# A change to a kernel

A Trainium2 kernel in Tile. Each change is traced through the code before it is run; then its result is given, and at the end why.

## The inputs

From the reference program:

~~~python
kernel_name = 'mk_conv_attn_hybrid_d4_conv_nchw128_5daa79'
~~~

The reference program's inputs, by name, type and shape:

~~~text
x: float32 [4, 128, 48, 48]
L0_conv_ln1_g: float32 [128]
L0_conv_ln1_b: float32 [128]
L0_conv_in_proj_w: float32 [512, 128]
L0_conv_conv_w: float32 [256, 1, 3, 3]
L0_conv_conv_b: float32 [256]
L0_conv_x_proj_w: float32 [4, 40, 256]
L0_conv_dt_w: float32 [4, 256, 8]
L0_conv_dt_b: float32 [4, 256]
L0_conv_A_logs: float32 [4, 256, 16]
L0_conv_Ds: float32 [4, 256]
L0_conv_outn_g: float32 [256]
L0_conv_outn_b: float32 [256]
L0_conv_out_proj_w: float32 [128, 256]
L1_conv_w_off: float32 [27, 128, 3, 3]
L1_conv_b_off: float32 [27]
L1_conv_weight: float32 [128, 128, 3, 3]
L1_conv_gamma: float32 [128]
L1_conv_beta: float32 [128]
L1_conv_run_mean: float32 [128]
L1_conv_run_var: float32 [128]
L2_attn_tok_W: float32 [128, 128]
L2_attn_tok_b: float32 [128]
L2_attn_ln1_g: float32 [8, 128]
L2_attn_ln1_b: float32 [8, 128]
L2_attn_Wq: float32 [8, 128, 128]
L2_attn_bq: float32 [8, 128]
L2_attn_Wk: float32 [8, 128, 128]
L2_attn_bk: float32 [8, 128]
L2_attn_Wv: float32 [8, 128, 128]
L2_attn_bv: float32 [8, 128]
L2_attn_Wo: float32 [8, 128, 128]
L2_attn_bo: float32 [8, 128]
L2_attn_ln2_g: float32 [8, 128]
L2_attn_ln2_b: float32 [8, 128]
L2_attn_W1: float32 [8, 128, 512]
L2_attn_b1: float32 [8, 512]
L2_attn_W2: float32 [8, 512, 128]
L2_attn_b2: float32 [8, 128]
L2_attn_proj: float32 [8, 44, 16]
L2_attn_enc_lin_W: float32 [128, 10]
L2_attn_enc_lin_b: float32 [10]
L2_attn_dec_lin_W: float32 [10, 128]
L2_attn_dec_lin_b: float32 [128]
L2_ffn_gate_w: float32 [64, 128]
L2_ffn_gate_b: float32 [64]
L2_ffn_weight1: float32 [64, 129, 512]
L2_ffn_weight2: float32 [64, 513, 128]
L3_attn_qkv_w: float32 [384, 128]
L3_attn_qkv_b: float32 [384]
L3_attn_out_w: float32 [128, 128]
L3_attn_out_b: float32 [128]
L3_ffn_gate_w: float32 [64, 128]
L3_ffn_gate_b: float32 [64]
L3_ffn_weight1: float32 [64, 129, 512]
L3_ffn_weight2: float32 [64, 513, 128]
~~~

## The kernel

This version passes the check below. Parts that the changes do not touch are left out, as marked.

~~~python
from contextlib import ExitStack
import numpy as np
import concourse.bass as bass
import concourse.tile as tile
from concourse import mybir
from concourse.masks import make_identity
F32 = mybir.dt.float32
I32 = mybir.dt.int32
AF = mybir.ActivationFunctionType
ALU = mybir.AluOpType
AX = mybir.AxisListType
PSUM = bass.MemoryType.PSUM
DRAM = bass.MemoryType.DRAM
P = 128
NB = 4
C = 128
HW = 48
L = HW * HW
NT = L // P
BLK = 384
NBLK = L // BLK
G3 = BLK // P
DI = 256
ND = DI // P
NS = 16
NR = 8
NK = 4
CH = 768
NCH = L // CH
TAPS = 9
TW = HW + 3
TROWS = TW * TW
NOFF = 3 * TAPS
NL = 8
NH2 = 8
DH2 = 16
NF = 44
DFF = 512
LAT = 10
FCH = -(-NH2 * NF // P)
VW = DH2 + 1
EPSF = 1e-4
NE = 64
# ... lines 44 to 46 left out
EG = 8
# ... lines 48 to 54 left out
class Env:
    def __init__(self, ctx, tc):
        self.tc, self.nc = tc, tc.nc
        nc = self.nc
        self.const = ctx.enter_context(tc.tile_pool(name="const", bufs=1))
        self.ident = self.const.tile([P, P], F32, name="ident")
        make_identity(nc, self.ident)
        self.ones_row = self.const.tile([1, P], F32, name="ones_row")
        nc.vector.memset(self.ones_row, 1.0)
        self.half = self.const.tile([P, NB * NT], F32, name="half")
        nc.vector.memset(self.half, -0.5)
def layer0(env, dr, io, table, offs):
    with ExitStack() as ctx:
        _layer0(ctx, env, dr, io, table, offs)
PIECES = [
    (k, c if k < 2 else NCH - 1 - c, c) for k in (0, 2, 1, 3) for c in range(NCH)
# ... lines 71 to 76 stand in the diff
    cp = ctx.enter_context(tc.tile_pool(name="l0c", bufs=1))
# ... lines 78 to 90 stand in the diff
    cw = load("l0_cw", [P, ND, TAPS])
    cb = load("l0_cb", [P, ND])
    xpT = load("l0_xpT", [P, ND, NK, NR + 2 * NS])
    dtT = load("l0_dtT", [NR, NK, DI])
    dtb = load("l0_dtb", [P, ND, NK])
    A = load("l0_Al", [P, ND, NK, NS])
    Ds = load("l0_Ds", [P, ND, NK])
    og = load("l0_og", [P, ND])
    ob = load("l0_ob", [P, ND])
# ... lines 100 to 105 stand in the diff
    nc.vector.reduce_sum(dsum, Ds, axis=AX.X)
    diag = cp.tile([P, ND, TAPS, P], F32, name="diag")
    for d in range(ND):
        for t in range(TAPS):
            nc.vector.tensor_scalar_mul(diag[:, d, t, :], ident, cw[:, d, t : t + 1])
    pads = [cp.tile([P, HW + 2, HW + 2], F32, name=f"pad{d}") for d in range(ND)]
    for pad in pads:
        nc.gpsimd.memset(pad, 0.0)
    u_hw = wp.tile([P, ND, L], F32, name="u_hw")
    u_wh = wp.tile([P, ND, L], F32, name="u_wh")
    y = wp.tile([P, ND, L], F32, name="y")
    zero = y.rearrange("p d f -> p (d f)")
    nc.gpsimd.memset(zero, 0.0)
    flat = table.rearrange("r c -> (r c)").rearrange("(p f) -> p f", p=P)
# ... lines 120 to 133 stand in the diff
                pad[:, 4 * r + t // 3 : 4 * r + t // 3 + 4, t % 3 : t % 3 + HW],
                start=t == 0,
                stop=t == TAPS - 1,
            )
    def by_row(a):
        return a.rearrange("p (r w) -> p r w", w=HW)
    def standardise(x):
        mv = sp.tile([P, G3, nc.vector.BN_AGGR_DIM], F32, name="mv")
        s6 = sp.tile([P, G3, nc.vector.BN_STATS_DIM], F32, name="s6")
        rstd = sp.tile([P, G3], F32, name="rstd")
        def first():
            for g in range(G3):
                nc.vector.bn_stats(out=s6[:, g, :], in_=x[:, g, :])
                nc.vector.bn_aggr(out=mv[:, g, :], in_=s6[:, g, :])
            nc.vector.tensor_scalar_add(rstd, mv[:, :, 1], 1e-5)
# ... lines 149 to 159 stand in the diff
        return first, second
    class Image:
        def __init__(self, b):
            self.b = b
            self.xn = dr.tile([P, L], F32, name="xn", bufs=2)
            self.y = dr.tile([P, ND, L], F32, name="yd", bufs=2)
            self.tok = dr.tile([L, C], F32, name="tok", bufs=2)
    def before(im, j):
        cols = bass.ts(j, BLK)
        t = {}
        def fetch():
# ... lines 171 to 208 stand in the diff
    def columns(d, i):
        w = slice(i * (CH // HW), (i + 1) * (CH // HW))
        nc.gpsimd.tensor_copy(
            u_wh[:, d, bass.ts(i, CH)].rearrange("p (w h) -> p w h", h=HW),
            u_hw[:, d, :].rearrange("p (h w) -> p w h", w=HW)[:, w, :],
        )
    def merged(lists, lag):
        out = []
        for t in range(max(i * lag + len(a) for i, a in enumerate(lists))):
            for i, a in enumerate(lists):
# ... lines 219 to 228 stand in the diff
            self.at = c * CH
    def prepare(x, before_it):
        k, at = x.k, x.at
        t = {}
        def u(d, lo, n):
            return (u_wh if k % 2 else u_hw)[:, d, at + lo : at + lo + n]
# ... lines 235 to 354 stand in the diff
        )
    def keep(x, n):
# ... lines 357 to 411 stand in the diff
        t = {}
        def fetch():
            t["yb"] = sp.tile([P, ND, BLK], F32, name="yb", bufs=1)
            nc.sync.dma_start(t["yb"], im.y[:, :, cols])
            t["xn"] = sp.tile([P, BLK], F32, name="xn")
            nc.sync.dma_start(t["xn"], im.xn[:, cols])
# ... lines 418 to 471 stand in the diff
                    "(y x) (q c) -> y x q c", x=TW, c=C
                )
                for q in range(4):
                    y0, x0 = 2 - q // 2, 2 - q % 2
                    nc.sync.dma_start(
                        tb[y0 : y0 + HW, x0 : x0 + HW, q, :],
                        im.tok.rearrange("(y x) c -> y x c", x=HW),
                    )
# ... lines 480 to 517 stand in the diff
        return (pieces[g // NS], g % NS) if 0 <= g < len(pieces) * NS else None
# ... lines 519 to 588 stand in the diff
    with ExitStack() as ctx:
        _layer1(ctx, env, io, table, offs, T)
def _layer1(ctx, env, io, table, offs, T):
    nc, tc, ident = env.nc, env.tc, env.ident
    cp = ctx.enter_context(tc.tile_pool(name="l1c", bufs=1))
    sp = ctx.enter_context(tc.tile_pool(name="l1s", bufs=2))
    ps = ctx.enter_context(tc.tile_pool(name="l1p", bufs=3, space=PSUM))
    po = ctx.enter_context(tc.tile_pool(name="l1o", bufs=2, space=PSUM))
    grid = cp.tile([P, 2, NT, TAPS], F32, name="grid")
    nc.sync.dma_start(grid, io["l1_grid"])
    w = cp.tile([P, TAPS, C], F32, name="w")
    nc.sync.dma_start(w, io["l1_w"])
    def row(name):
        t = cp.tile([P, C], F32, name=name)
        nc.scalar.dma_start(t, io[name].to_broadcast([P, C]))
        return t
    scale, shift, mean, var = (row("l1_" + n) for n in ("gamma", "beta", "mean", "var"))
# ... lines 606 to 608 left out
    nc.vector.tensor_mul(scale, scale, var)
    nc.vector.tensor_mul(mean, mean, scale)
    nc.vector.tensor_sub(shift, shift, mean)
    for t in range(TAPS):
        nc.vector.tensor_mul(w[:, t, :], w[:, t, :], scale)
    for b in range(NB):
        o = sp.tile([P, NT, NOFF], F32, name="o")
        nc.sync.dma_start(o, offs[:, b * NT : (b + 1) * NT, :])
        pos = sp.tile([P, 2, NT, TAPS], F32, name="pos")
        for a in range(2):
            nc.vector.tensor_add(pos[:, a], o[:, :, a * TAPS : (a + 1) * TAPS], grid[:, a])
        nc.vector.tensor_scalar(pos, pos, -2.0, float(HW), op0=ALU.max, op1=ALU.min)
        ti = sp.tile([P, 2, NT, TAPS], I32, name="ti")
        nc.vector.tensor_copy(ti, pos)
        fl = sp.tile([P, 2, NT, TAPS], F32, name="fl")
        nc.vector.tensor_copy(fl, ti)
        gt = sp.tile([P, 2, NT, TAPS], F32, name="gt")
        nc.vector.tensor_tensor(gt, fl, pos, ALU.is_gt)
        nc.vector.tensor_sub(fl, fl, gt)
        far = sp.tile([P, 2, NT, TAPS], F32, name="far")
        nc.vector.tensor_sub(far, pos, fl)
        near = sp.tile([P, 2, NT, TAPS], F32, name="near")
        nc.vector.tensor_scalar(near, far, -1.0, 1.0, op0=ALU.mult, op1=ALU.add)
        adr = sp.tile([P, NT, TAPS], F32, name="adr")
        nc.vector.tensor_scalar(
            adr, fl[:, 0], float(TW), float(2 * TW + 2 + b * TROWS), op0=ALU.mult, op1=ALU.add
        )
        nc.vector.tensor_add(adr, adr, fl[:, 1])
        idx = sp.tile([P, NT * TAPS], I32, name="idx")
        nc.vector.tensor_copy(idx, adr.rearrange("p t k -> p (t k)"))
        m = sp.tile([P, NT, TAPS], F32, name="m")
        nc.scalar.activation(m, o[:, :, 2 * TAPS :], AF.Sigmoid)
        nc.vector.tensor_mul(near[:, 0], near[:, 0], m)
        nc.vector.tensor_mul(far[:, 0], far[:, 0], m)
        wq = sp.tile([P, NT, TAPS, 4], F32, name="wq")
# ... lines 644 to 647 left out
        for i in range(NT):
            sT = sp.tile([P, TAPS, P], F32, name="sT")
            for t0 in range(0, TAPS, 3):
                pt = ps.tile([P, 3, P], F32, name="pt")
                for t in range(t0, t0 + 3):
                    g = sp.tile([P, 4 * C], F32, name="g", bufs=8)
                    j = i * TAPS + t
# ... lines 655 to 661 left out
                    nc.vector.tensor_mul(
                        gw,
                        g.rearrange("p (q c) -> p q c", c=C),
                        wq[:, i, t, :].unsqueeze(2).to_broadcast([P, 4, C]),
                    )
                    for q in range(4):
                        nc.tensor.matmul(
                            pt[:, t - t0, :], gw[:, q, :], ident, start=q == 0, stop=q == 3
# ... lines 670 to 676 left out
def moments(env, pool, src):
# ... lines 678 to 684 left out
    rstd = pool.tile([P, n], F32, name="rstd", tag="rstd")
# ... lines 686 to 688 left out
def normed_T(env, sp, ps, src, mean, rstd, i0, out, scale=1.0, bias=None):
    nc = env.nc
    xn = sp.tile([P, G3, C], F32, name="xn", tag="xn")
# ... lines 692 to 701 left out
    pt = ps.tile([P, BLK], F32, name="pt", tag="ps")
# ... lines 703 to 707 left out
        nc.scalar.activation(out, pt, AF.Identity, bias=bias, scale=scale)
# ... lines 709 to 715 left out
NCOL = B1 + DFF // P
def _layer2(ctx, env, io, T):
    nc, tc, ident, ones = env.nc, env.tc, env.ident, env.ones_row
    cp = ctx.enter_context(tc.tile_pool(name="l2c", bufs=1))
    wp = ctx.enter_context(tc.tile_pool(name="l2w", bufs=2))
    bp = ctx.enter_context(tc.tile_pool(name="l2b", bufs=3))
    sp = ctx.enter_context(tc.tile_pool(name="l2s", bufs=2))
    dr = ctx.enter_context(tc.tile_pool(name="l2d", bufs=1, space=DRAM))
    ps = ctx.enter_context(tc.tile_pool(name="l2p", bufs=7, space=PSUM))
# ... lines 725 to 729 left out
    def psum(*shape):
        return ps.tile(list(shape), F32, name="psum", tag="ps")
    cols = load("l2_cols", [P, NL, NCOL])
# ... lines 733 to 756 left out
    def at(b, j):
        return slice(b * NT + j * G3, b * NT + (j + 1) * G3)
    def stats():
        mv = sp.tile([P, NT, nc.vector.BN_AGGR_DIM], F32, name="mv", bufs=20)
        rstd = sp.tile([P, NT], F32, name="rstd", bufs=20)
        return mv, rstd
    def measure(st, b, j):
        mv, rstd = st
# ... lines 765 to 768 left out
    def finish(st, t0, t1):
        mv, rstd = st
# ... lines 771 to 773 left out
    def normed(st, b, j, engine, name):
        mv, rstd = st
        xn = sp.tile([P, G3, C], F32, name=name, bufs=1)
        for g in range(G3):
            i = j * G3 + g
            engine.tensor_scalar(
                xn[:, g, :],
                h[:, b * NT + i, :],
                mv[:, i, 0:1],
                rstd[:, i : i + 1],
                op0=ALU.subtract,
                op1=ALU.mult,
            )
        return xn
# ... lines 788 to 794 left out
    for b in range(NB):
# ... lines 796 to 801 left out
        for j in range(NBLK):
# ... lines 803 to 806 left out
            pp = psum(P, G3, C)
# ... lines 808 to 812 left out
    def weights(i):
# ... lines 814 to 824 left out
    def prepare(w):
        nc.gpsimd.tensor_scalar_mul(w["proj"], w["proj"], DH2**-0.25)
        w["wv17"] = wp.tile([P, NH2, VW], F32, name="wv17")
        nc.gpsimd.memset(w["wv17"], 0.0)
        nc.gpsimd.tensor_copy(
            w["wv17"][:, :, :DH2], w["wv"].rearrange("p (h d) -> p h d", d=DH2)
        )
        rows = w["rows"]
        pb = psum(1, C)
        nc.tensor.matmul(pb, w["col"](BV), w["wo"], start=True, stop=True)
        nc.vector.tensor_add(rows[:, 0, :], rows[:, 0, :], pb)
        pb = psum(P, 2, C)
        nc.tensor.matmul(pb, ones, rows.rearrange("p r c -> p (r c)"), start=True, stop=True)
        w["bias"] = wp.tile([P, 2, C], F32, name="bias")
        nc.scalar.copy(w["bias"], pb)
    def biased(w, r, b, j):
        hb = h[:, at(b, j), :]
        nc.gpsimd.tensor_add(hb, hb, w["bias"][:, r : r + 1, :].to_broadcast([P, G3, C]))
# ... lines 843 to 851 left out
        nc.scalar.activation(sq, pa, AF.Square, bias=b0)
# ... lines 853 to 855 left out
    class Layer:
        def __init__(self, i, first):
            self.w = weights(i)
            self.latent = i + 1 == NL // 2
            self.first = first
            self.second = [stats() for b in range(NB)]
            self.after = [stats() for b in range(NB)]
            self.image = [{} for b in range(NB)]
            self.block = {}
# ... lines 865 to 871 left out
    def k1(y, n):
        t, s, b, j = block(y, n)
        col = y.w["col"]
        if j % (NBLK // 2) == 0:
            s.setdefault("dk", []).append(bp.tile([P, NT // 2, NH2 * NF], F32, name="dk"))
            s.setdefault("v", []).append(bp.tile([P, NT // 2, NH2, VW], F32, name="v"))
# ... lines 878 to 880 left out
        pt = psum(P, BLK)
        transposed(t["xn"], pt)
        t["xT"] = sp.tile([P, BLK], F32, name="xT", bufs=LAG + 2)
        nc.scalar.activation(
# ... lines 885 to 887 left out
            bias=col(LN1B),
            scale=col(LN1G),
# ... lines 890 to 922 left out
    def largest_keys(s):
# ... lines 924 to 927 left out
        def tokens():
            nc.vector.reduce_max(km, s["kmax"].rearrange("p t h -> p h t"), axis=AX.X)
            xs = sp.tile([P, 1], F32, name="xs1")
            nc.vector.reduce_sum(xs, s["xs"], axis=AX.X)
            s["xb"] = sp.tile([P, P], F32, name="xb")
            nc.vector.tensor_scalar_mul(s["xb"], full, xs)
            s["pc"] = pcp.tile([P, FCH, NH2 * VW], F32, name="pc")
            s["kv"] = sp.tile([P, FCH, NH2 * VW], F32, name="kv")
# ... lines 936 to 942 left out
        def spread():
# ... lines 944 to 948 left out
        return [wait, wait, partitions, spread]
# ... lines 950 to 1023 left out
    def q4(y, n):
        t, s, b, j = block(y, n)
        po = psum(P, BLK)
# ... lines 1027 to 1029 left out
    def q5(y, n):
        t, s, b, j = block(y, n)
        pp = psum(P, G3, C)
# ... lines 1033 to 1048 left out
        pt = psum(P, BLK)
# ... lines 1050 to 1061 left out
        pp = psum(P, G3, C)
# ... lines 1063 to 1082 left out
        pt = psum(P, BLK)
# ... lines 1084 to 1090 left out
        pz = psum(LAT, BLK)
# ... lines 1092 to 1098 left out
        pp = psum(P, G3, C)
# ... lines 1100 to 1110 left out
    def do(step, slot):
        if 0 <= slot < NL * NBL:
            i, n = divmod(slot, NBL)
            step(layers[i], n)
    pieces = []
# ... lines 1116 to 1126 left out
        for slot in range(-1, NL * NBL + FLAG + 3):
# ... lines 1128 to 1168 left out
def _experts(ctx, env, io, pre, T):
    nc, tc, ident = env.nc, env.tc, env.ident
    cp = ctx.enter_context(tc.tile_pool(name=pre + "c", bufs=1))
    wp = ctx.enter_context(tc.tile_pool(name=pre + "w", bufs=2))
    sp = ctx.enter_context(tc.tile_pool(name=pre + "s", bufs=2))
    ps = ctx.enter_context(tc.tile_pool(name=pre + "p", bufs=8, space=PSUM))
    w1_io, w2_io = io[pre + "w1"], io[pre + "w2"]
    npair = NB // 2
    def psum(*shape):
        return ps.tile(list(shape), F32, name="psum", tag="ps")
# ... lines 1179 to 1200 left out
        mean, rstd = moments(env, sp, Tb)
# ... lines 1202 to 1228 left out
        total = sp.tile([P, 1], F32, name="total")
        nc.scalar.activation(p, p, AF.Exp, bias=mx, accum_out=total)
# ... lines 1231 to 1234 left out
        rest = sp.tile([P, L], F32, name="rest", bufs=1)
# ... lines 1236 to 1279 left out
        po = psum(P, EG, NB)
# ... lines 1281 to 1291 left out
        pt = psum(P, C)
# ... lines 1293 to 1313 left out
def _layer3(ctx, env, io, T):
    nc, tc, ident = env.nc, env.tc, env.ident
    cp = ctx.enter_context(tc.tile_pool(name="l3c", bufs=1))
    bp = ctx.enter_context(tc.tile_pool(name="l3b", bufs=2))
    sp = ctx.enter_context(tc.tile_pool(name="l3s", bufs=2))
    ps = ctx.enter_context(tc.tile_pool(name="l3p", bufs=1, space=PSUM))
    pa = ctx.enter_context(tc.tile_pool(name="l3a", bufs=1, space=PSUM))
    pb = ctx.enter_context(tc.tile_pool(name="l3x", bufs=2, space=PSUM))
    po = ctx.enter_context(tc.tile_pool(name="l3o", bufs=1, space=PSUM))
# ... lines 1323 to 1326 left out
    def psum(*shape):
        return ps.tile(list(shape), F32, name="ps", tag="ps")
# ... lines 1329 to 1335 left out
    spread = [cp.tile([P, G3, P], F32, name=f"spread{i}") for i in range(NP3)]
    values = [cp.tile([P, NT, NH3, 2 * DH3], F32, name=f"v{i}") for i in range(2)]
    class Image:
        def __init__(self, b):
            self.b = b
            self.T = T[:, b * NT : (b + 1) * NT, :]
            self.v = values[b % 2]
    def normed(im):
        t = {}
        def some(g0):
            if g0 == 0:
                t["st"] = sp.tile([P, NT, nc.vector.BN_STATS_DIM], F32, name="st")
                im.mv = sp.tile([P, NT, nc.vector.BN_AGGR_DIM], F32, name="mv")
                im.rstd = sp.tile([P, NT], F32, name="rstd")
                im.q = bp.tile([P, NP3, L], F32, name="q")
                im.k = bp.tile([P, NP3, L], F32, name="k")
            for g in range(g0, g0 + G3):
                nc.vector.bn_stats(out=t["st"][:, g, :], in_=im.T[:, g, :])
                nc.vector.bn_aggr(out=im.mv[:, g, :], in_=t["st"][:, g, :])
            if g0 + G3 == NT:
                nc.vector.tensor_scalar_add(im.rstd, im.mv[:, :, 1], 1e-5)
                nc.gpsimd.tensor_tensor(im.rstd, im.rstd, env.half[:, :NT], ALU.pow)
        return [lambda g0=g0: some(g0) for g0 in range(0, NT, G3)]
    def prepare(im, j):
        at = bass.ts(j, BLK)
        t = {}
        def norm():
            t["xn"] = sp.tile([P, G3, C], F32, name="xn")
# ... lines 1364 to 1373 left out
        def turn():
            pt = psum(P, BLK)
            for g in range(G3):
                nc.tensor.transpose(pt[:, bass.ts(g, P)], t["xn"][:, g, :], ident)
            t["xT"] = sp.tile([P, BLK], F32, name="xT")
            nc.scalar.copy(t["xT"], pt)
        def project(s, p):
            pq = psum(P, BLK)
            nc.tensor.matmul(pq, w_qk[:, s, p, :], t["xT"], start=True, stop=True)
            if s:
                nc.scalar.activation(
                    im.k[:, p, at], pq, AF.Identity, bias=b_qk[:, s, p : p + 1]
                )
            else:
                nc.vector.tensor_scalar(
                    im.q[:, p, at],
                    pq,
                    b_qk[:, s, p : p + 1],
                    DH3**-0.5,
                    op0=ALU.add,
                    op1=ALU.mult,
                )
# ... lines 1396 to 1440 left out
        parts = [
            lambda i=i, s=s: part(i, s)
            for i in range(j * G3, (j + 1) * G3)
            for s in range(-(-(i + 1) * P // 512))
        ]
        return parts, take
    def output(im, j, oT):
        def project():
            pp = psum(P, G3, C)
            for g in range(G3):
                nc.tensor.matmul(pp[:, g, :], oT[:, bass.ts(g, P)], oT_w, start=True, stop=False)
                nc.tensor.matmul(pp[:, g, :], env.ones_row, o_b, start=False, stop=True)
            dst = im.T[:, j * G3 : (j + 1) * G3, :]
            nc.vector.tensor_add(dst, dst, pp)
        return project
    class Block:
        def __init__(self, im, j, p):
            self.im, self.j, self.p = im, j, p
            self.last = (j + 1) * G3 - 1
    def scores(x, t):
        g0 = max(t - x.j * G3, 0)
        cols = slice(g0 * P, BLK)
# ... lines 1463 to 1487 left out
        g0 = max(t - x.j * G3, 0)
        cols = slice(g0 * P, BLK)
# ... lines 1490 to 1501 left out
            raw = sp.tile([P, BLK], F32, name="raw")
# ... lines 1503 to 1531 left out
    images = [Image(b) for b in range(NB)]
# ... lines 1533 to 1538 left out
    with tc.manual_schedule(engines=ORDERED):
# ... lines 1540 to 1543 left out
        parts, take = largest(images[0], 0, 0)
        run(parts + [take])
        others = [s for j in range(1, NBLK) for s in prepare(images[0], j)]
        waiting, done, doing = [], [], []
        for i, x in enumerate(blocks):
# ... lines 1549 to 1559 left out
            for t in range(n):
# ... lines 1561 to 1567 left out
                waiting.append((x, t))
                if len(waiting) > UNIT_LAG:
                    y, s = waiting.pop(0)
# ... lines 1571 to 1584 left out
def program(tc, io, out):
    with ExitStack() as ctx:
        env = Env(ctx, tc)
        nc = tc.nc
        with ExitStack() as conv:
            dr = conv.enter_context(tc.tile_pool(name="dr", bufs=1, space=DRAM))
# ... lines 1591 to 1594 left out
            T = state.tile([P, NB * NT, C], F32, name="T")
# ... lines 1596 to 1600 left out
        with tc.tile_pool(name="outs", bufs=3) as sp, tc.tile_pool(
            name="outp", bufs=4, space=PSUM
        ) as ps:
            for b in range(NB):
                for j in range(NBLK):
                    pt = ps.tile([P, BLK], F32, name="pt")
# ... lines 1607 to 1655 left out
    cols = [l2["ln1_g"], l2["ln1_b"], l2["bq"], swapped(l2["bq"]), l2["bk"], swapped(l2["bk"])]
# ... lines 1657 to 1712 left out
    for pre, name in (("f2_", "L2_ffn_"), ("f3_", "L3_ffn_")):
# ... lines 1714 to 1733 left out
~~~

## The check

Each version is built for the chip and then run in the instruction-level simulator with its race detector on. The run must end, and the outputs must be finite and agree with the reference within bounds. A version can fail by a data race, a semaphore race, a deadlock, NaN or inf, wrong values, a read of memory that it has not written, or a refusal by the build. The simulator fills memory that was never written with NaN and refuses most reads of bytes that still belong to an earlier tile. Tile gives a tile its slot at its first write; tiles of one tag take their slots in the order in which the code first writes them, while other ready work may be reordered; a deadlock over slots is found when the kernel is built.

## Change 1, to the kernel above

~~~diff
--- before.py
+++ after.py
@@ -71,6 +71,8 @@
 ]
 NPI = len(PIECES)
 TPC = CH // P
+AHEAD = 2
+HBUF = AHEAD + 2
 HB = BLK // 2
 def _layer0(ctx, env, dr, io, table, offs):
     nc, tc, ident = env.nc, env.tc, env.ident
@@ -78,13 +80,14 @@
     wp = ctx.enter_context(tc.tile_pool(name="l0w", bufs=1))
     sp = ctx.enter_context(tc.tile_pool(name="l0s", bufs=2))
     ps = ctx.enter_context(tc.tile_pool(name="l0p", bufs=3, space=PSUM))
+    pf = ctx.enter_context(tc.tile_pool(name="l0f", bufs=2, space=PSUM))
     py = ctx.enter_context(tc.tile_pool(name="l0y", bufs=1, space=PSUM))
     def load(name, shape):
         t = cp.tile(shape, F32, name=name)
         nc.sync.dma_start(t, io[name])
         return t
     def psum(*shape):
-        return ps.tile(list(shape), F32, name="ps", tag="ps")
+        return pf.tile(list(shape), F32, name="pf", tag="pf")
     ln_g = load("l0_ln_g", [P, 1])
     ln_b = load("l0_ln_b", [P, 1])
     ipT = load("l0_ipT", [P, 2 * DI])
@@ -100,6 +103,8 @@
     opT = load("l0_opT", [P, ND, C])
     woT = load("l1_woT", [P, TAPS, NOFF])
     bo = load("l1_bo", [NOFF, 1])
+    one = cp.tile([P, 1], F32, name="one")
+    nc.vector.memset(one, 1.0)
     nc.scalar.activation(A, A, AF.Exp)
     nc.vector.tensor_scalar_mul(A, A, -1.0)
     dsum = cp.tile([P, ND], F32, name="dsum")
@@ -120,14 +125,12 @@
     for i in range(0, flat.shape[1], ND * L):
         w = min(ND * L, flat.shape[1] - i)
         nc.sync.dma_start(flat[:, i : i + w], zero[:, :w])
-    b0 = py.tile([P, 2, 512], F32, name="b0").rearrange("p b f -> p (b f)")[:, :CH]
-    yp = py.tile([P, ND * CH // 512, 512], F32, name="yp")
-    yp = yp.rearrange("p b f -> p (b f)").rearrange("p (d f) -> p d f", d=ND)
-    bank = [(d * CH + m * P) // 512 for m in range(TPC) for d in range(ND)]
+    pair = ND * 2 * P
+    yp = py.tile([P, TPC // 2, pair], F32, name="yp")
     def rows_of(pad, j):
         return pad[:, 1 + 8 * j : 9 + 8 * j, 1 : 1 + HW]
-    def taps(pp, weights, pad, r):
-        for t in range(TAPS):
+    def taps(pp, weights, pad, r, lo, hi):
+        for t in range(lo, hi):
             nc.tensor.matmul(
                 pp,
                 weights[:, t, :],
@@ -149,11 +152,11 @@
             nc.gpsimd.tensor_tensor(rstd, rstd, env.half[:, :G3], ALU.pow)
         def second():
             for g in range(G3):
-                nc.vector.tensor_scalar(
+                nc.vector.scalar_tensor_tensor(
                     x[:, g, :],
                     x[:, g, :],
                     mv[:, g, 0:1],
-                    rstd[:, g : g + 1],
+                    rstd[:, g : g + 1].to_broadcast([P, x.shape[2]]),
                     op0=ALU.subtract,
                     op1=ALU.mult,
                 )
@@ -171,38 +174,49 @@
             t["xb"] = sp.tile([P, BLK], F32, name="xb")
             nc.sync.dma_start(t["xb"], io["x"][im.b][:, cols])
         def turn():
-            pt = psum(P, G3, C)
+            t["pt"] = pt = psum(P, G3, C)
             for g in range(G3):
                 nc.tensor.transpose(pt[:, g, :], t["xb"][:, bass.ts(g, P)], ident)
+        def turned():
             t["xt"] = sp.tile([P, G3, C], F32, name="xt")
-            nc.scalar.copy(t["xt"], pt)
+            nc.scalar.copy(t["xt"], t.pop("pt"))
             t["first"], t["second"] = standardise(t["xt"])
         def back():
-            pt = psum(P, BLK)
+            t["pt"] = pt = psum(P, BLK)
             for g in range(G3):
                 nc.tensor.transpose(pt[:, bass.ts(g, P)], t["xt"][:, g, :], ident)
+        def normed():
             t["xn"] = sp.tile([P, BLK], F32, name="xn")
-            nc.scalar.activation(t["xn"], pt, AF.Identity, bias=ln_b, scale=ln_g)
+            nc.scalar.activation(t["xn"], t.pop("pt"), AF.Identity, bias=ln_b, scale=ln_g)
             nc.sync.dma_start(im.xn[:, cols], t["xn"])
         def project(d):
-            pp = psum(P, BLK)
-            nc.tensor.matmul(pp, ipT[:, bass.ts(d, P)], t["xn"], start=True, stop=True)
-            nc.vector.tensor_copy(rows_of(pads[d], j), by_row(pp))
+            t["pp"] = psum(P, BLK)
+            nc.tensor.matmul(t["pp"], ipT[:, bass.ts(d, P)], t["xn"], start=True, stop=True)
+        def padded(d):
+            nc.vector.tensor_copy(rows_of(pads[d], j), by_row(t.pop("pp")))
         return [
             fetch,
             turn,
+            turned,
             lambda: t["first"](),
             lambda: t["second"](),
             back,
+            normed,
             lambda: project(0),
-            lambda: project(1),
+            lambda: (padded(0), project(1)),
+            lambda: padded(1),
         ]
     def convolve(d, r):
-        pp = psum(P, HB)
-        taps(pp, diag[:, d], pads[d], r)
-        nc.scalar.activation(
-            u_hw[:, d, bass.ts(r, HB)], pp, AF.Identity, bias=cb[:, d : d + 1]
-        )
+        t = {}
+        def third(i):
+            if i == 0:
+                t["pp"] = psum(P, HB)
+            taps(t["pp"], diag[:, d], pads[d], r, 3 * i, 3 * i + 3)
+        def out():
+            nc.scalar.activation(
+                u_hw[:, d, bass.ts(r, HB)], t.pop("pp"), AF.Identity, bias=cb[:, d : d + 1]
+            )
+        return [lambda: third(0), lambda: third(1), lambda: third(2), out]
     def activate():
         for d in range(ND):
             nc.scalar.activation(u_hw[:, d, :], u_hw[:, d, :], AF.Silu)
@@ -219,10 +233,18 @@
                 if 0 <= t - i * lag < len(a):
                     out.append(a[t - i * lag])
         return out
+    def chained(lists):
+        out = []
+        for a in lists:
+            if out:
+                last, head = out.pop(), a[0]
+                out.append(lambda last=last, head=head: (last(), head()))
+                a = a[1:]
+            out += a
+        return out
     def pre(im):
-        steps = merged([before(im, j) for j in range(NBLK)], 3)
-        convs = [lambda d=d, r=r: convolve(d, r) for r in range(L // HB) for d in range(ND)]
-        return steps + convs + [activate]
+        items = merged([before(im, j) for j in range(NBLK)], 4)
+        return items + chained([convolve(d, r) for r in range(L // HB) for d in range(ND)]) + [activate]
     class Piece:
         def __init__(self, im, k, c, ci):
             self.im, self.k, self.c, self.ci = im, k, c, ci
@@ -235,120 +257,125 @@
         def project(s):
             if s == 0:
                 t["xd"] = sp.tile([NR + NS, CH], F32, name="xd", bufs=1)
-            pp = psum(NR + NS, BLK)
+            t["pp"] = psum(NR + NS, BLK)
             for d in range(ND):
                 nc.tensor.matmul(
-                    pp,
+                    t["pp"],
                     xpT[:, d, k, : NR + NS],
                     u(d, s * BLK, BLK),
                     start=d == 0,
                     stop=d == ND - 1,
                 )
-            nc.scalar.copy(t["xd"][:, bass.ts(s, BLK)], pp)
+        def projected(s):
+            nc.scalar.copy(t["xd"][:, bass.ts(s, BLK)], t.pop("pp"))
             if s == CH // BLK - 1:
                 x.rows = dr.tile([NS, CH], F32, name="rows", bufs=2)
                 nc.sync.dma_start(x.rows, t["xd"][NR:, :])
-        def tokens():
-            pp = psum(P, TPC, 2 * NS)
-            for m in range(TPC):
+        def tokens(m0):
+            if m0 == 0:
+                t["bc"] = psum(P, TPC, 2 * NS)
+            for m in range(m0, m0 + TPC // 2):
                 for d in range(ND):
                     nc.tensor.matmul(
-                        pp[:, m, :],
+                        t["bc"][:, m, :],
                         u(d, m * P, P),
                         xpT[:, d, k, NR:],
                         start=d == 0,
                         stop=d == ND - 1,
                     )
+        def by_token():
             x.bc = sp.tile([P, TPC, 2 * NS], F32, name="bct")
-            nc.vector.tensor_copy(x.bc, pp)
+            nc.vector.tensor_copy(x.bc, t.pop("bc"))
         def raw(s, d):
+            t["pp"] = psum(P, BLK)
+            nc.tensor.matmul(
+                t["pp"],
+                dtT[:, k, bass.ts(d, P)],
+                t["xd"][:NR, bass.ts(s, BLK)],
+                start=True,
+                stop=True,
+            )
+        def parts(s, d):
             if s == 0 and d == 0:
                 x.delta = sp.tile([P, ND, CH], F32, name="delta")
                 t["e"] = sp.tile([P, ND, CH], F32, name="e", bufs=1)
             sub = bass.ts(s, BLK)
-            pp = psum(P, BLK)
-            nc.tensor.matmul(
-                pp, dtT[:, k, bass.ts(d, P)], t["xd"][:NR, sub], start=True, stop=True
-            )
             bias = dtb[:, d, k : k + 1]
+            pp = t.pop("pp")
             nc.scalar.activation(t["e"][:, d, sub], pp, AF.Abs, bias=bias)
             nc.vector.tensor_scalar(x.delta[:, d, sub], pp, bias, 0.0, op0=ALU.add, op1=ALU.max)
         def exps(d):
             nc.scalar.activation(t["e"][:, d, :], t["e"][:, d, :], AF.Exp, scale=-1.0)
+        def rounded(d):
+            if d == 0:
+                x.du = sp.tile([P, ND, CH], F32, name="du")
+            nc.vector.scalar_tensor_tensor(
+                x.du[:, d, :],
+                t["e"][:, d, :],
+                1.0,
+                one.to_broadcast([P, CH]),
+                op0=ALU.add,
+                op1=ALU.subtract,
+            )
         def rest(d):
-            r = sp.tile([P, CH], F32, name=f"du{d}", bufs=1 + d)
-            t["r", d] = r
-            nc.vector.tensor_scalar(r, t["e"][:, d, :], 1.0, -1.0, op0=ALU.add, op1=ALU.add)
-            nc.vector.scalar_tensor_tensor(
-                r, r, -1.0, t["e"][:, d, :], op0=ALU.mult, op1=ALU.add
-            )
+            r = x.du[:, d, :]
+            nc.vector.tensor_tensor(r, t["e"][:, d, :], r, ALU.subtract)
         def log():
             nc.scalar.activation(t["e"], t["e"], AF.Ln, bias=1.0)
-        def total(d):
+        def total(d, which):
             dl = x.delta[:, d, :]
-            nc.vector.tensor_add(dl, dl, t["e"][:, d, :])
-            nc.vector.tensor_add(dl, dl, t["r", d])
+            nc.vector.tensor_add(dl, dl, which[:, d, :])
         def inputs(d):
-            nc.vector.tensor_mul(t["r", d], x.delta[:, d, :], u(d, 0, CH))
-            if d:
-                x.du1 = t["r", d]
-        def turn(m0):
-            if m0 == 0:
-                x.duT = sp.tile([P, TPC, P], F32, name="duT")
-            pt = psum(P, TPC // 2, P)
-            for m in range(TPC // 2):
-                nc.tensor.transpose(pt[:, m, :], t["r", 0][:, bass.ts(m0 + m, P)], ident)
-            nc.scalar.copy(x.duT[:, m0 : m0 + TPC // 2, :], pt)
+            nc.vector.tensor_mul(x.du[:, d, :], x.delta[:, d, :], u(d, 0, CH))
         def carry():
-            x.last = x.at0 = None
             x.before = before_it if x.ci else None
             if x.ci < NCH - 1:
                 x.carry = sp.tile([P, ND, NS], F32, name="carry")
-        steps = [lambda s=s: project(s) for s in range(CH // BLK)]
-        steps += [lambda s=s, d=d: raw(s, d) for s in range(CH // BLK) for d in range(ND)]
-        steps += [lambda: exps(0), lambda: exps(1), tokens, lambda: rest(0)]
-        steps += [lambda: rest(1), log, carry]
-        steps += [lambda: total(0), lambda: inputs(0), lambda: total(1), lambda: turn(0)]
-        steps += [lambda: inputs(1), lambda: turn(TPC // 2)]
-        return steps
+        return [
+            lambda: project(0),
+            lambda: (projected(0), project(1)),
+            lambda: (projected(1), raw(0, 0)),
+            lambda: (parts(0, 0), raw(0, 1)),
+            lambda: (parts(0, 1), raw(1, 0)),
+            lambda: (parts(1, 0), raw(1, 1)),
+            lambda: parts(1, 1),
+            lambda: (exps(0), tokens(0)),
+            lambda: (exps(1), tokens(TPC // 2)),
+            lambda: rounded(0),
+            lambda: (by_token(), rest(0)),
+            lambda: rounded(1),
+            lambda: rest(1),
+            log,
+            carry,
+            lambda: total(0, x.du),
+            lambda: total(0, t["e"]),
+            lambda: inputs(0),
+            lambda: total(1, x.du),
+            lambda: total(1, t["e"]),
+            lambda: inputs(1),
+        ]
     def spread(x, n):
-        x.dB = x.__dict__.get("dB", {})
-        x.dB[n] = sp.tile([P, TPC, P], F32, name="dB")
-        nc.gpsimd.affine_select(
-            out=x.dB[n],
-            in_=x.bc[:, :, n : n + 1].to_broadcast([P, TPC, P]),
-            pattern=[[0, TPC], [1, P]],
-            compare_op=ALU.is_equal,
-            fill=0.0,
-            base=0,
-            channel_multiplier=-1,
-        )
         x.rB = x.__dict__.get("rB", {})
         x.rB[n] = sp.tile([P, CH], F32, name="rB", bufs=3)
         nc.sync.dma_start(x.rB[n], x.rows[n : n + 1, :].to_broadcast([P, CH]))
+    def times_b(x, n):
+        h = sp.tile([P, ND, CH], F32, name="h", bufs=HBUF)
+        x.__dict__.setdefault("h", {})[n] = h
+        for d in range(ND):
+            nc.gpsimd.tensor_mul(h[:, d, :], x.du[:, d, :], x.rB[n])
+        del x.rB[n]
     def decay(x, n, d):
         dA = sp.tile([P, CH], F32, name=f"dA{d}")
         x.__dict__.setdefault("dA", {})[n, d] = dA
         nc.scalar.activation(dA, x.delta[:, d, :], AF.Exp, scale=A[:, d, x.k, n : n + 1])
-    def times_b(x, n):
-        for m in range(TPC):
-            nc.tensor.matmul(
-                b0[:, bass.ts(m, P)], x.duT[:, m, :], x.dB[n][:, m, :], start=True, stop=True
-            )
-        del x.dB[n]
     def scan(x, n, d):
-        if d == 0:
-            h = sp.tile([P, ND, CH], F32, name="h")
-            x.__dict__.setdefault("h", {})[n] = h
-            nc.vector.tensor_mul(h[:, 1, :], x.du1, x.rB.pop(n))
-        h = x.h[n]
-        out, b, da = h[:, d, :], h[:, 1, :] if d else b0, x.dA.pop((n, d))
+        h, da = x.h[n][:, d, :], x.dA.pop((n, d))
         if x.k >= 2:
-            out, b, da = out[:, ::-1], b[:, ::-1], da[:, ::-1]
+            h, da = h[:, ::-1], da[:, ::-1]
         nc.vector.tensor_tensor_scan(
-            out,
+            h,
             da,
-            b,
+            h,
             initial=0.0 if x.before is None else x.before.carry[:, d, n : n + 1],
             op0=ALU.mult,
             op1=ALU.add,
@@ -357,55 +384,65 @@
         if x.ci < NCH - 1:
             end = CH - 1 if x.k < 2 else 0
             nc.gpsimd.tensor_copy(x.carry[:, :, n : n + 1], x.h[n][:, :, end : end + 1])
-    def turn(x, n, m):
-        if m % 2 == 0:
-            x.tt = psum(P, 2, DI)
-        for d in range(ND):
-            nc.tensor.transpose(
-                x.tt[:, m % 2, bass.ts(d, P)], x.h[n][:, d, bass.ts(m, P)], ident
-            )
-        if m % 2:
-            for i in range(m - 1, m + 1):
-                hs = sp.tile([P, DI], F32, name="hs", bufs=6)
-                x.__dict__.setdefault("hs", {})[n, i] = hs
-                nc.scalar.activation(
-                    hs, x.tt[:, i % 2, :], AF.Copy, scale=x.bc[:, i, NS + n : NS + n + 1]
-                )
-    def back(x, n, m):
-        hs = x.hs.pop((n, m))
-        for d in range(ND):
-            i = m * ND + d
-            nc.tensor.matmul(
-                yp[:, d, bass.ts(m, P)],
-                hs[:, bass.ts(d, P)],
-                ident,
-                is_transpose=True,
-                start=n == 0 and bank[i] not in bank[:i],
-                stop=n == NS - 1 and bank[i] not in bank[i + 1 :],
-            )
-        if m == TPC - 1:
+    def turn(x, n, q):
+        tt = ps.tile([P, 2, DI], F32, name="ps", tag="ps")
+        for m in range(2):
+            for d in range(ND):
+                nc.tensor.transpose(
+                    tt[:, m, bass.ts(d, P)], x.h[n][:, d, bass.ts(2 * q + m, P)], ident
+                )
+        for m in range(2):
+            hs = sp.tile([P, DI], F32, name="hs", bufs=6)
+            x.__dict__.setdefault("hs", {})[n, q, m] = hs
+            nc.scalar.activation(
+                hs, tt[:, m, :], AF.Copy, scale=x.bc[:, 2 * q + m, NS + n : NS + n + 1]
+            )
+    def back(x, n, q):
+        for m in range(2):
+            hs = x.hs.pop((n, q, m))
+            for d in range(ND):
+                nc.tensor.matmul(
+                    yp[:, q, (2 * d + m) * P : (2 * d + m + 1) * P],
+                    hs[:, bass.ts(d, P)],
+                    ident,
+                    is_transpose=True,
+                    start=n == 0 and m == 0 and d == 0,
+                    stop=n == NS - 1 and m == 1 and d == ND - 1,
+                )
+        if q == TPC // 2 - 1:
             del x.h[n]
-    def collect(x):
-        for d in range(ND):
-            if x.k % 2:
-                w0 = x.c * (CH // HW)
-                dst = y[:, d, :].rearrange("p (h w) -> p w h", w=HW)
-                dst = dst[:, w0 : w0 + CH // HW, :]
-                src = yp[:, d, :].rearrange("p (w h) -> p w h", h=HW)
-            else:
-                dst, src = y[:, d, x.at : x.at + CH], yp[:, d, :]
-            if x.k == 0:
+    def collect(x, q):
+        lo, hi = q * 2 * P, (q + 1) * 2 * P
+        yq = yp[:, q, :].rearrange("p (d f) -> p d f", d=ND)
+        if x.k == 0:
+            for d in range(ND):
                 nc.vector.scalar_tensor_tensor(
-                    dst,
-                    u_hw[:, d, x.at : x.at + CH],
+                    y[:, d, x.at + lo : x.at + hi],
+                    u_hw[:, d, x.at + lo : x.at + hi],
                     dsum[:, d : d + 1],
-                    src,
+                    yq[:, d, :],
                     op0=ALU.mult,
                     op1=ALU.add,
                 )
-            else:
+        elif x.k % 2 == 0:
+            dst = y[:, :, x.at + lo : x.at + hi]
+            nc.vector.tensor_add(dst, dst, yq)
+        else:
+            by_col = y.rearrange("p d (h w) -> p d w h", w=HW)
+            at, w0 = lo, x.c * (CH // HW)
+            while at < hi:
+                w, r = divmod(at, HW)
+                whole = (hi - at) // HW if r == 0 else 0
+                end = at + whole * HW if whole else min(hi, (w + 1) * HW)
+                src = yq[:, :, at - lo : end - lo]
+                if whole:
+                    dst = by_col[:, :, w0 + w : w0 + w + whole, :]
+                    src = src.rearrange("p d (w h) -> p d w h", h=HW)
+                else:
+                    dst = by_col[:, :, w0 + w, r : r + end - at]
                 nc.vector.tensor_add(dst, dst, src)
-        if (x.k, x.c, x.ci) == PIECES[-1]:
+                at = end
+        if (x.k, x.c, x.ci) == PIECES[-1] and q == TPC // 2 - 1:
             nc.sync.dma_start(x.im.y, y)
     def after(im, j):
         cols = bass.ts(j, BLK)
@@ -418,54 +455,63 @@
             t["xb"] = sp.tile([P, BLK], F32, name="xb")
             nc.sync.dma_start(t["xb"], io["x"][im.b][:, cols])
         def turn_y(g0, g1):
-            if g0 == 0:
-                t["yt"] = sp.tile([P, G3, DI], F32, name="yt", bufs=1)
-            pt = psum(P, g1 - g0, DI)
+            t["pt"] = pt = psum(P, g1 - g0, DI)
             for g in range(g0, g1):
                 for d in range(ND):
                     nc.tensor.transpose(
                         pt[:, g - g0, bass.ts(d, P)], t["yb"][:, d, bass.ts(g, P)], ident
                     )
-            nc.scalar.copy(t["yt"][:, g0:g1, :], pt)
+        def turned(g0, g1):
+            if g0 == 0:
+                t["yt"] = sp.tile([P, G3, DI], F32, name="yt", bufs=1)
+            nc.scalar.copy(t["yt"][:, g0:g1, :], t.pop("pt"))
             if g1 == G3:
                 t["first"], t["second"] = standardise(t["yt"])
         def back_y(d):
+            t["pt"] = pt = psum(P, BLK)
+            for g in range(G3):
+                nc.tensor.transpose(pt[:, bass.ts(g, P)], t["yt"][:, g, bass.ts(d, P)], ident)
+        def normed(d):
             if d == 0:
                 t["yn"] = sp.tile([P, ND, BLK], F32, name="yn", bufs=1)
-            pt = psum(P, BLK)
-            for g in range(G3):
-                nc.tensor.transpose(pt[:, bass.ts(g, P)], t["yt"][:, g, bass.ts(d, P)], ident)
             nc.scalar.activation(
                 t["yn"][:, d, :],
-                pt,
+                t.pop("pt"),
                 AF.Identity,
                 bias=ob[:, d : d + 1],
                 scale=og[:, d : d + 1],
             )
         def gate(d):
-            if d == 0:
-                t["z"] = sp.tile([P, ND, BLK], F32, name="z", bufs=1)
-            pz = psum(P, BLK)
+            t["pz", d] = psum(P, BLK)
             nc.tensor.matmul(
-                pz, ipT[:, DI + d * P : DI + (d + 1) * P], t["xn"], start=True, stop=True
-            )
-            nc.scalar.activation(t["z"][:, d, :], pz, AF.Silu)
+                t["pz", d],
+                ipT[:, DI + d * P : DI + (d + 1) * P],
+                t["xn"],
+                start=True,
+                stop=True,
+            )
+        def silu():
+            t["z"] = sp.tile([P, ND, BLK], F32, name="z", bufs=1)
+            for d in range(ND):
+                nc.scalar.activation(t["z"][:, d, :], t.pop(("pz", d)), AF.Silu)
         def gated():
             nc.vector.tensor_mul(t["yn"], t["yn"], t["z"])
         def project():
-            po = psum(P, BLK)
+            t["po"] = psum(P, BLK)
             for d in range(ND):
                 nc.tensor.matmul(
-                    po, opT[:, d, :], t["yn"][:, d, :], start=d == 0, stop=d == ND - 1
-                )
-            nc.vector.tensor_add(t["xb"], t["xb"], po)
+                    t["po"], opT[:, d, :], t["yn"][:, d, :], start=d == 0, stop=d == ND - 1
+                )
+        def added():
+            nc.vector.tensor_add(t["xb"], t["xb"], t.pop("po"))
             nc.gpsimd.tensor_copy(rows_of(pads[0], j), by_row(t["xb"]))
         def to_table():
-            pt = psum(P, G3, P)
+            t["pt"] = pt = psum(P, G3, P)
             for g in range(G3):
                 nc.tensor.transpose(pt[:, g, :], t["xb"][:, bass.ts(g, P)], ident)
+        def out():
             xt = sp.tile([P, G3, C], F32, name="xt")
-            nc.scalar.copy(xt, pt)
+            nc.scalar.copy(xt, t.pop("pt"))
             nc.sync.dma_start(im.tok[cols, :].rearrange("(g p) c -> p g c", p=P), xt)
             if j == NBLK - 1:
                 tb = table[im.b * TROWS : (im.b + 1) * TROWS, :].rearrange(
@@ -480,38 +526,60 @@
         return [
             fetch,
             lambda: turn_y(0, 2),
-            lambda: turn_y(2, 3),
+            lambda: (turned(0, 2), turn_y(2, 3)),
+            lambda: turned(2, 3),
             lambda: t["first"](),
             lambda: t["second"](),
             lambda: back_y(0),
-            lambda: back_y(1),
+            lambda: (normed(0), back_y(1)),
+            lambda: normed(1),
             lambda: gate(0),
             lambda: gate(1),
+            silu,
             gated,
             project,
+            added,
             to_table,
+            out,
         ]
     def offsets(im, j):
-        fo = {}
+        t = {}
+        def third(i, n):
+            if n == 0:
+                t["pp"] = psum(NOFF, HB)
+            taps(t["pp"], woT, pads[0], 2 * j + i, 3 * n, 3 * n + 3)
         def rows(i):
             if i == 0:
-                fo[0] = sp.tile([NOFF, BLK], F32, name="fo", bufs=1)
-            pf = psum(NOFF, HB)
-            taps(pf, woT, pads[0], 2 * j + i)
-            nc.scalar.activation(fo[0][:, bass.ts(i, HB)], pf, AF.Identity, bias=bo)
+                t["fo"] = sp.tile([NOFF, BLK], F32, name="fo", bufs=1)
+            nc.scalar.activation(
+                t["fo"][:, bass.ts(i, HB)], t.pop("pp"), AF.Identity, bias=bo
+            )
         def turn():
-            pt = psum(P, G3, NOFF)
+            t["pt"] = pt = psum(P, G3, NOFF)
             for g in range(G3):
-                nc.tensor.transpose(pt[:, g, :], fo[0][:, bass.ts(g, P)], ident[:NOFF, :NOFF])
+                nc.tensor.transpose(
+                    pt[:, g, :], t["fo"][:, bass.ts(g, P)], ident[:NOFF, :NOFF]
+                )
+        def out():
             ft = sp.tile([P, G3, NOFF], F32, name="ft")
-            nc.vector.tensor_copy(ft, pt)
+            nc.vector.tensor_copy(ft, t.pop("pt"))
             i0 = im.b * NT + j * G3
             nc.sync.dma_start(offs[:, i0 : i0 + G3, :], ft)
-        return [lambda: rows(0), lambda: rows(1), turn]
+        return [
+            lambda: third(0, 0),
+            lambda: third(0, 1),
+            lambda: third(0, 2),
+            lambda: (rows(0), third(1, 0)),
+            lambda: third(1, 1),
+            lambda: third(1, 2),
+            lambda: rows(1),
+            turn,
+            out,
+        ]
     def post(im):
-        return merged([after(im, j) for j in range(NBLK)], 12) + [
-            s for j in range(NBLK) for s in offsets(im, j)
-        ]
+        return merged([after(im, j) for j in range(NBLK)], 17) + chained(
+            [offsets(im, j) for j in range(NBLK)]
+        )
     images = [Image(b) for b in range(NB)]
     pieces = [Piece(images[b], *p) for b in range(NB) for p in PIECES]
     def step_of(g):
@@ -519,70 +587,64 @@
     def do(part, g, *rest):
         if step_of(g):
             part(*step_of(g), *rest)
+    class Lane:
+        def __init__(self, items, places):
+            self.items, self.places, self.at, self.done = items, places, 0, 0
+        def go(self):
+            self.at += 1
+            while self.done * self.places < len(self.items) * min(self.at, self.places):
+                self.items[self.done]()
+                self.done += 1
     with tc.manual_schedule(engines=ORDERED):
         for s in pre(images[0]) + prepare(pieces[0], None):
             s()
-        do(spread, 0)
-        do(spread, 1)
-        do(decay, 0, 0)
-        do(decay, 0, 1)
-        do(times_b, 0)
-        urgent, others, pending = [], [], []
-        def fill(both):
-            if urgent:
-                urgent.pop(0)()
-            if others and (both or not urgent):
-                others.pop(0)()
+        for g in range(AHEAD + 1):
+            do(spread, g)
+        for g in range(AHEAD):
+            do(times_b, g)
         for d in range(ND):
-            for j in range(NCH):
-                columns(d, j)
-        for g in range(len(pieces) * NS + 1):
+            do(decay, 0, d)
+        lanes = {}
+        def fill():
+            for lane in lanes.values():
+                lane.go()
+        for g in range(len(pieces) * NS + 2):
             i, n = divmod(g, NS)
-            last = i + 1 >= len(pieces)
-            if n == 0 and not last:
-                b, p = divmod(i, NPI)
-                if p == 0 and b:
-                    pending = post(images[b - 1])
-                if p == NPI // 2 - 1:
-                    while others:
-                        others.pop(0)()
-                if p == NPI // 2 and b + 1 < NB:
-                    while others:
-                        others.pop(0)()
-                    others += pre(images[b + 1])
-                if p == NPI - 1:
-                    while others:
-                        others.pop(0)()
-                urgent += prepare(pieces[i + 1], pieces[i])
-            fill(n % 2)
-            do(spread, g + 2)
+            b, p = divmod(i, NPI)
+            if n == 0 and i + 1 < len(pieces):
+                lanes["next"] = Lane(prepare(pieces[i + 1], pieces[i]), 3 * (NS - AHEAD) - 1)
+            if (p, n) == (0, 2) and b < NB:
+                items = post(images[b - 1]) if b else []
+                cols = [lambda d=d, j=j: columns(d, j) for j in range(NCH) for d in range(ND)]
+                gap = len(items) // len(cols)
+                for q, c in enumerate(cols):
+                    items.insert(q * (gap + 1), c)
+                lanes["image"] = Lane(items, 3 * (5 * NS - 2))
+            if (p, n) == (5, 0) and b + 1 < NB:
+                lanes["image"] = Lane(pre(images[b + 1]), 3 * 6 * NS)
+            ended = pieces[i - 1] if n == 1 and 0 < i <= len(pieces) else None
+            if ended:
+                collect(ended, 0)
+            fill()
+            do(spread, g + AHEAD + 1)
+            do(times_b, g + AHEAD)
             do(scan, g, 0)
+            if ended:
+                collect(ended, 1)
             do(scan, g, 1)
-            do(keep, g)
-            for m in range(4):
-                do(turn, g - 1, m)
+            do(keep, g - 1)
+            do(turn, g - 1, 0)
+            do(back, g - 2, 2)
+            if ended:
+                collect(ended, 2)
             do(decay, g + 1, 0)
-            fill(True)
+            fill()
+            do(turn, g - 1, 1)
             do(back, g - 1, 0)
+            do(decay, g + 1, 1)
+            fill()
+            do(turn, g - 1, 2)
             do(back, g - 1, 1)
-            do(turn, g - 1, 4)
-            do(turn, g - 1, 5)
-            do(back, g - 1, 2)
-            do(back, g - 1, 3)
-            do(times_b, g + 1)
-            do(decay, g + 1, 1)
-            do(back, g - 1, 4)
-            do(back, g - 1, 5)
-            if n == 0 and i:
-                collect(pieces[i - 1])
-                if pending:
-                    others += pending
-                    others += [lambda d=d, j=j: columns(d, j) for j in range(NCH) for d in range(ND)]
-                pending = []
-            fill(True)
-            if n == NS - 4:
-                while urgent:
-                    urgent.pop(0)()
         for s in post(images[-1]):
             s()
 def layer1(env, io, table, offs, T):
~~~

### Trace

1. The diff in order.
- Constants `AHEAD = 2`, `HBUF = 4`.
- PSUM: new pool `l0f`, tag `pf`, 2 slots. `psum()` moves to it; tag `ps` (3 slots) serves only the scan's `turn`. `yp` becomes [P, 3, 512] and `b0` goes.
- New tile `one`; `taps` takes a range; `standardise` uses a broadcast `rstd`.
- `before`, `convolve`, `prepare`, `after` and `offsets` are split, so a PSUM tile lives in `t` from one item to a later one.
- `dB`, `duT`, `du0` and `du1` go; `du` (2 slots) and `h` (4 slots) carry the scan input.
- `turn`, `back` and `collect` work on pairs of token tiles.
- `urgent`/`others` become two `Lane` objects, run by three `fill()` calls per step.

2. PSUM total: `ps` 3 banks, `pf` 2 banks (largest request [P, 2, 256] = 2048 B, one bank), `yp` 3 x 2048 B = 3 banks. The sum is 8 of 8, so it fits.

3. SBUF bytes per partition, rounded to 32. Constants: env 1312; `l0c` 39616 (`diag` 9216, `pads` 20032, `dtT` 4096, `ipT` 2048, `xpT` 1280, `opT` 1024, `woT` 992, the rest 928). `l0w` is 3 x 18432 = 55296. `l0s`: xb/xt/xn 9216, statistics 320, xd 3072, bct 1536, delta 12288, e 6144, du 12288, carry 256, rB 9216, h 24576, dA 12288, hs 6144, yb/yt/yn/z 12288, fo 1536, ft 704 = 111872. Total 208096. The Trainium skill's SBUF page gives 224 − 16, about 208 KiB. There are about 4,700 bytes to spare.

4. New operands. `one` is memset before any use. In `rounded`, (e+1)−1 goes to `du`, and `rest` gives e − du before `log` overwrites `e`; `total` then adds both. The values equal the old ones. `times_b` runs on gpsimd with SBUF operands only.

5. Does `h` with 4 slots stall? At step g `times_b` writes h of g+2. Live are g+1, g and g−1. The last readers of h[g−2] are `keep(g-2)` and `turn(g-2, 2)`, both in step g−1. `back` reads only `hs`. Four slots suffice.

6. `yp` across a piece boundary, step n=1. Bank 0: last `back` of the ended piece ran at n=0, `collect(ended, 0)` stands first, then `back(g - 1, 0)` with `start=True`. Bank 1 is the same in order. Bank 2: `back(g - 2, 2)`, then `collect(ended, 2)`, and n=0's first write comes in step n=2. One start per bank clears the whole 2 KiB, and each bank has only its own group. Closed.

7. Image data. Columns finish at fill 3·(5·16−2) = 234, the last fill of p=4, before `prepare` of p=6. `pre` of the next image spans p=5 to p=10, and `prepare` of its first piece starts at p=11. `u_hw` is last read by `prepare` of p=5, which runs in p=4. No value is overwritten early.

8. Who holds `pf` in the "next" lane? `prepare` has 21 items over 41 places. Item m runs at the smallest a with 41m < 21a. Item 0 runs at fill 1, item 6 (`parts(1, 1)`) at 12, item 7 (`exps(0), tokens(0)`) at 14 since 287 < 294, item 8 at 16, item 10 (`by_token`) at 20. So `t["bc"]` holds one slot from fill 14 until the DVE copy in fill 20.

9. Who holds `pf` in the "image" lane? `before` has 10 items, six lists merged with lag 4 = 60. Convolutions: 24 x 4 − 23 = 73. With `activate`, 134 items over 288 places. The merged order begins m0..m3 = block 0 items 0 to 3; m4 = block 0 item 4; m5 = block 1 fetch; m6 = block 0 `back`; m7 = block 1 `turn`; m8 = block 0 `normed`; m9 = block 1 `turned`. Times: m6 1728 < 134a gives 13; m7 2016 gives 16; m8 2304 gives 18; m9 2592 gives 20.

10. Both lanes start together at (p, n) = (5, 0): the new "next" lane is made at n == 0 and the `pre` lane in the same step, so their fill counts agree. At fill 14 the slots are: block 0's `back` tile (since 13) and `bc` (since 14). Fill 16 is the first fill of n=5. There m7 executes `t["pt"] = pt = psum(P, G3, C)` and three transposes into it. This is a third live tile with two slots. The serial prologue does not show it, since `pre` alone peaks at two.

11. Could the third tile simply wait? The earliest release is m8, `nc.scalar.activation(t["xn"], t.pop("pt"), ...)` in fill 18; the other is `by_token` in fill 20. Between fill 16 and fill 18 stand `turn(g - 1, 0)` and `turn(g - 1, 1)`. Each puts transposes on PE and then `nc.scalar.activation(hs, tt[:, m, :], ...)` on ACT. In written order PE stands at m7's transpose, waiting for the slot. The scan transposes are behind it. ACT stands at the `hs` activations, which need those transposes, and m8's activation is behind them. The DVE copy `by_token` at fill 20 cannot help either: its lane's `tokens(TPC // 2)` at fill 16 is ahead of m7, but later scans precede it on DVE; those need `dA` from ACT's `decay(g + 1, ...)`, which also stand behind the `hs` activations. The scan of g+1 at the next step thus blocks DVE before fill 20. The cycle closes.

12. The closing condition is that the ordered engines include PE, ACT and DVE, under `tc.manual_schedule(engines=ORDERED)`. The definition of `ORDERED` is left out. The hand-interleaved turn/back/decay order has meaning only if those queues keep it. If `ORDERED` includes PE, PE cannot pass the blocked one itself.

13. Another place, briefly: in `after`, `gate(0)` and `gate(1)` hold two `pf` tiles until `silu`, beside whatever "next" holds. Forecast: arithmetic, data order and space hold up, with about 4,700 bytes of SBUF free.

14. Forecast: arithmetic, data order and space hold up, with SBUF the tightest at 4896 bytes free. The `pf` tag needs three live tiles at piece 5, step 5 of the first image, with two slots, and the release stands behind the blocked write. The slot cycle would be found while the kernel is built. The remaining doubt is the unprinted `ORDERED`.

Verdict before the run: it deadlocks (chance of passing: 17 in 100).

### Result

The version deadlocked.

~~~text
DeadlockException: Deadlock detected!
Tile xb_6086 (needed by I-6087, InstDMACopy from kernel.py::175) is waiting for a slot of tag 'xb' (without tag= or offset=, a tile's tag is its name) of pool 'l0s' (bufs=2); all of that tag's slots are held by xb_5293, xb_5682.
Tile h_5455 (needed by I-5456, InstTensorTensor from kernel.py::365) is waiting for a slot of tag 'h' (without tag= or offset=, a tile's tag is its name) of pool 'l0s' (bufs=4); all of that tag's slots are held by h_5212, h_5273, h_5331, h_5400.
Tile pf_5394 (needed by I-5395, InstMatmult from kernel.py::179) is waiting for a slot of tag 'pf' (without tag= or offset=, a tile's tag is its name) of pool 'l0f' (bufs=2); all of that tag's slots are held by pf_5325, pf_5352.
Tile rB_5573 (needed by I-5574, InstDMACopy from kernel.py::360) is waiting for a slot of tag 'rB' (without tag= or offset=, a tile's tag is its name) of pool 'l0s' (bufs=3); all of that tag's slots are held by rB_5398, rB_5453, rB_5514.
If the tiles on a line above must be live at the same time, raise bufs= for their tag or give some of them another tag.
  line 1792, in kernel: with tile.TileContext(nc) as tc:
~~~

## Trying a fix

Steps 8 to 11 found it: `pf_5394`, needed by I-5395 at kernel.py::179, is block 1's `turn` tile; `pf_5325` and `pf_5352` match block 0's `back` tile and `bc`. The `xb`, `h` and `rB` lines follow. A third `pf` slot is needed; self-contained scan turns can yield one.

~~~diff
--- before.py
+++ after.py
@@ -80,6 +80,6 @@
     wp = ctx.enter_context(tc.tile_pool(name="l0w", bufs=1))
     sp = ctx.enter_context(tc.tile_pool(name="l0s", bufs=2))
-    ps = ctx.enter_context(tc.tile_pool(name="l0p", bufs=3, space=PSUM))
-    pf = ctx.enter_context(tc.tile_pool(name="l0f", bufs=2, space=PSUM))
+    ps = ctx.enter_context(tc.tile_pool(name="l0p", bufs=2, space=PSUM))
+    pf = ctx.enter_context(tc.tile_pool(name="l0f", bufs=3, space=PSUM))
     py = ctx.enter_context(tc.tile_pool(name="l0y", bufs=1, space=PSUM))
     def load(name, shape):
~~~

The next lane holds at most one `pf` tile. The image lane holds at most two: `back` with `turn` in `before`, or both `gate` tiles in `after`. Three slots cover every overlap. Each scan `turn` writes and reads its `ps` tile in one call, so two slots cannot close a cycle. PSUM stays at 2 + 3 + 3 = 8 banks. The remaining risk is a fault in later, unreached steps. Chance of passing: 85 in 100.

The patched version passed the check.

The run confirms that three `pf` slots let the build finish and that two `ps` slots suffice; the patched version was not run on a chip. The patch cures the fault and keeps the open tiles across items. It gives up one slot of `ps`, so at most two scan `turn` tiles can be in flight. It also covers the overlap with both `gate` tiles in `after`, so no other place needs mending.

## Why change 1 failed

A PSUM tile left open from one item to a later one keeps its slot through whatever the code writes between them. The lanes share one tag, so their open tiles add up, and here the freeing ACT and DVE work is written behind scan work that queues after the blocked write. The code and the message bear this out. In the original kernel the item that filled such a tile also drained it, so none stayed open across scan work.

On a chip. The build stops while the instructions are being ordered, so no program exists and nothing reaches a chip.

The trace in hindsight. The forecast was right, and by the reported cause: steps 8 to 11 decided it, and their fill numbers recount correctly.

Step 4 is false in "The values equal the old ones": `total` now adds `x.du` before `t["e"]`, the reverse of before, so they agree only up to rounding.

Step 7 is false in "Columns finish at fill 3·(5·16−2) = 234": that is the last fill of the lane, and the last column item runs at fill 196 for image 0 (5·234 < 6·196) and at fill 194 with a `post` list. Its conclusion still holds.

Step 12 rested on the left-out `ORDERED`; the result settles that doubt in favour of the cycle. Step 13 is false in "from image 1's post": the first `post` in a lane is that of image 0, made by `post(images[b - 1])` at b = 1 while image 1 is scanned. In the patched version its two `gate` tiles and the one tile of `prepare` fit in the three `pf` slots.

To carry over. When PSUM tiles are left open between items of interleaved lanes, add up the open tiles of all lanes sharing a tag at each fill. Where the sum exceeds the slots, check whether the freeing copy stands behind work that queues after the blocked write.
